# Gated linear cross-attention followed by a top-two mixture of experts

A Trainium2 kernel in Tile, and a series of changes to it. Each change is traced through the code, then its result is given.

For each of four batches the kernel builds key-value sums from context tiles, projects queries and gates, and adds the attention output to `xs`; `choose` picks two experts per token and `dispatch` scatters normalized token rows into one region per expert of the DRAM tensor `stream`. `run` loads tiles of 128 rows from `stream`, transposes them on VectorE, multiplies them by the chosen expert's weights on TensorE and scatters the results into `result`; 17 tiles run early, in the last batch, and up to 22 run late. `fetch`, `add` and `store` read the results back, weight them with `gates` and write the output. Matmuls keep program order on TensorE, most loads keep it on the sync queue, and tracked dependencies order the rest, except where `tc.declare_no_dep` exempts a pair or `behind` or `tc.issue_after` adds an edge. Work tiles rotate through small tags such as `qT` (four slots), `cT` (three) and the PSUM tag `mm` (six).

## The inputs

The reference program's inputs, by name, type and shape:

~~~text
x: float32 [4, 512, 512]
ctx_2048: float32 [4, 1024, 512]
L0_xattn_Wq: float32 [512, 512]
L0_xattn_Wg: float32 [512, 512]
L0_xattn_bg: float32 [512]
L0_xattn_Wkv: float32 [1024, 512]
L0_xattn_Wo: float32 [512, 512]
L0_ffn_Wr: float32 [512, 8]
L0_ffn_We: float32 [8, 512, 512]
L0_ffn_be: float32 [8, 512]
~~~

## The kernel

This version passes the check below.

~~~python
from contextlib import ExitStack, nullcontext
import concourse.bass as bass
import concourse.tile as tile
from concourse import mybir
from concourse._compat import with_exitstack
from concourse.bass import ds, ts
from concourse.masks import make_identity
F32 = mybir.dt.float32
I32 = mybir.dt.int32
U32 = mybir.dt.uint32
AF = mybir.ActivationFunctionType
ALU = mybir.AluOpType
AX = mybir.AxisListType
ET = mybir.EngineType
P = 128
B, L, S, D = 4, 512, 1024, 512
E, F = 8, 512
HD = 32
NC = D // P
NT = L // P
NS = S // P
LN_EPS = 1e-5
ATTN_EPS = 1e-6
BIG = 3.0e38
TOK = B * L
ROW = D + 2
CAP = TOK + P
SLOTS = E * CAP
EARLY = (2 * L * (B - 1) - E * (P - 1) + P - 1) // P
ALLT = (2 * TOK + E * (P - 1)) // P
LATE = ALLT - EARLY
SURE = LATE - 4
DONE_2 = E
DONE_3 = (2 * L * (B - 1) + E * (P - 1)) // P - EARLY
GROUPS = 3
@with_exitstack
def xattn_moe_kernel(
    ctx: ExitStack,
    tc: tile.TileContext,
    x: bass.AP,
    cT: bass.AP,
    wq: bass.AP,
    wg: bass.AP,
    bg: bass.AP,
    wkv: bass.AP,
    wo: bass.AP,
    wr: bass.AP,
    we: bass.AP,
    be: bass.AP,
    out: bass.AP,
):
    nc = tc.nc
    PSUM = bass.MemoryType.PSUM
    DRAM = bass.MemoryType.DRAM
    const = ctx.enter_context(tc.tile_pool(name="const", bufs=1))
    wpool = ctx.enter_context(tc.tile_pool(name="weights", bufs=1))
    xpool = ctx.enter_context(tc.tile_pool(name="x", bufs=B * NT))
    cpool = ctx.enter_context(tc.tile_pool(name="ctx", bufs=3))
    kvpool = ctx.enter_context(tc.tile_pool(name="kv", bufs=3))
    big = ctx.enter_context(tc.tile_pool(name="big", bufs=1))
    work = ctx.enter_context(tc.tile_pool(name="work", bufs=2))
    small = ctx.enter_context(tc.tile_pool(name="small", bufs=2))
    pmm = ctx.enter_context(tc.tile_pool(name="pmm", bufs=6, space=PSUM))
    pkv = ctx.enter_context(tc.tile_pool(name="pkv", bufs=1, space=PSUM))
    dram = ctx.enter_context(tc.tile_pool(name="dram", bufs=1, space=DRAM))
    stream = dram.tile([SLOTS + P, ROW], F32, name="stream")
    result = dram.tile([2 * TOK + LATE * P, F], F32, name="result")
    def matmul(**operands):
        tc.keep_in_program_order(nc.tensor.matmul(**operands))
    def transpose(dst, src):
        tc.keep_in_program_order(nc.tensor.transpose(dst, src, ident))
    latest = {}
    def load(dst, src):
        latest["load"] = nc.sync.dma_start(out=dst, in_=src)
        tc.keep_in_program_order(latest["load"])
    def load_ctx(b, s):
        t = cpool.tile([P, ROW], F32, tag="cT", name=f"cT_{b}_{s}")
        t = t[:, 0:D].rearrange("p (c n) -> p c n", n=P)
        load(t, cT[b, s])
        return t
    def load_x(b):
        tiles = []
        for t in range(NT):
            xt = xpool.tile([P, D], F32, tag="x", name=f"x_{b}_{t}")
            load(xt, x[b, t])
            tiles.append(xt)
        return tiles
    wkv_sb = wpool.tile([P, NC, 2 * D], F32, tag="wkv", name="wkv_sb")
    wq_sb = wpool.tile([P, NC, D], F32, tag="wq", name="wq_sb")
    wg_sb = wpool.tile([P, NC, D], F32, tag="wg", name="wg_sb")
    wo_sb = wpool.tile([P, NC, D], F32, tag="wo", name="wo_sb")
    wr_sb = wpool.tile([P, NC, E], F32, name="wr_sb")
    bg_sb = wpool.tile([P, NC], F32, name="bg_sb")
    we_sb = wpool.tile([P, E, NC, F], F32, name="we_sb")
    we_rows = we.rearrange("e (c f) i n -> e i f c n", f=HD)
    ctx_tiles = {}
    first = cpool.tile([P, ROW], F32, tag="cT", name="cT_0_0")
    ctx_tiles[0, 0] = first[:, 0:D].rearrange("p (c n) -> p c n", n=P)
    for half in range(2):
        for c in range(NC):
            if half == 0:
                tc.keep_in_program_order(
                    nc.scalar.dma_start(out=ctx_tiles[0, 0][:, c, :], in_=cT[0, 0, :, c, :])
                )
            load(wkv_sb[:, c, ts(half, D)], wkv[:, c, ts(half, D)])
        if half == 0:
            ctx_tiles[0, 1] = load_ctx(0, 1)
    ctx_tiles[0, 2] = load_ctx(0, 2)
    xs = {0: load_x(0)}
    turned = [(g, 0, g * HD, P - g * HD) for g in range(NC)]
    turned += [(g, P - g * HD, 0, g * HD) for g in range(1, NC)]
    wg_in = big.tile([P, NC, D], F32, tag="aT", name="wg_in")
    load(wg_in, wg)
    for g, a, b, n in turned:
        nc.gpsimd.tensor_copy(
            wg_sb[:, :, g * P + b : g * P + b + n], wg_in[:, :, g * P + a : g * P + a + n]
        )
        load(bg_sb[b : b + n, g : g + 1], bg[a : a + n, g : g + 1])
    load(wq_sb, wq)
    load(wr_sb, wr)
    for g, a, b, n in turned:
        load(wo_sb[b : b + n, g, :], wo[a : a + n, g, :])
    ident = const.tile([P, P], F32, name="ident")
    make_identity(nc, ident)
    eps_sb = const.tile([P, 1], F32, name="eps_sb")
    nc.gpsimd.memset(eps_sb, LN_EPS)
    rank = const.tile([P, NT, E], F32, name="rank")
    region = const.tile([P, NT, E], F32, name="region")
    for e in range(E):
        nc.gpsimd.memset(rank[:, :, e : e + 1], float(E - e))
        nc.gpsimd.memset(region[:, :, e : e + 1], float(CAP * e))
    h_kv = const.tile([P, NC, HD], F32, name="h_kv")
    h_ks = const.tile([P, NC, HD], F32, name="h_ks")
    nc.gpsimd.memset(h_ks, 0.0)
    spread = const.tile([P, NC, HD], F32, name="spread")
    nc.gpsimd.memset(spread, 1.0)
    for g in range(NC):
        r = slice(g * HD, (g + 1) * HD)
        for i in range(NC):
            o = (i + g) % NC
            nc.gpsimd.affine_select(
                out=spread[r, o, :], in_=spread[r, o, :], pattern=[[0, HD]],
                compare_op=ALU.is_equal, fill=0.0, base=-i, channel_multiplier=1,
            )
    ones = const.tile([P, P], F32, name="ones")
    nc.gpsimd.memset(ones, 1.0)
    before = const.tile([P, P], F32, name="before")
    nc.gpsimd.memset(before, 1.0)
    nc.gpsimd.affine_select(
        out=before, in_=before, pattern=[[1, P]], compare_op=ALU.is_gt, fill=0.0,
        base=0, channel_multiplier=-1,
    )
    def numbers(name, pattern, shape, base=0, channel=0, dtype=F32):
        t = const.tile(shape, dtype, name=name)
        nc.gpsimd.iota(
            t, pattern=pattern, base=base, channel_multiplier=channel,
            allow_small_or_imprecise_dtypes=True,
        )
        return t
    home = numbers("home", [[2 * P, B * NT]], [P, B * NT], channel=2)
    empty = const.tile([P, ROW], F32, name="empty")
    nc.gpsimd.memset(empty, 0.0)
    nc.gpsimd.memset(empty[:, D : D + 1], float(2 * SLOTS))
    unread = numbers("unread", [[P, LATE]], [P, LATE], base=2 * TOK, channel=1)
    expert_no = numbers("expert_no", [[0, GROUPS], [1, E]], [P, GROUPS, E])
    tile_no = numbers("tile_no", [[1, LATE]], [P, LATE])
    steps = numbers("steps", [[0, E], [P, TOK // P]], [P, E, TOK // P])
    def feature_map(dst, src):
        ex = work.tile([P, D], F32, tag="ex", name="ex")
        nc.vector.tensor_scalar(ex, src, 0.0, None, ALU.min)
        nc.scalar.activation(ex, ex, AF.Exp)
        nc.vector.scalar_tensor_tensor(dst, src, 0.0, ex, ALU.max, ALU.add)
    def layernorm_stats(tiles):
        mv = small.tile([P, NT, 2], F32, tag="mv", name="mv")
        for t in range(NT):
            st = small.tile([P, 6], F32, tag="st", name="st")
            nc.vector.bn_stats(st, tiles[t])
            nc.vector.bn_aggr(mv[:, t, :], st)
        rstd = small.tile([P, NT], F32, tag="rstd", name="rstd")
        nc.scalar.activation(rstd, mv[:, :, 1], AF.Sqrt, bias=eps_sb)
        nc.vector.reciprocal(rstd, rstd)
        return mv, rstd
    def normalize(dst, xt, t, mv, rstd):
        nc.vector.tensor_scalar(
            dst, xt, mv[:, t, 0:1], rstd[:, t : t + 1], ALU.subtract, ALU.mult
        )
    def transposed(dst, src):
        pt = pmm.tile([P, NC, P], F32, tag="mm", name="pt")
        for c in range(NC):
            transpose(pt[:, c, :], src[:, ts(c, P)])
        nc.scalar.copy(dst, pt)
    def normalized_T(xT, t, tiles, mv, rstd):
        xn = work.tile([P, D], F32, tag="ex", name="xn")
        normalize(xn, tiles[t], t, mv, rstd)
        transposed(xT[:, :, ts(t, P)], xn)
    def new_xT():
        return big.tile([P, NC, L], F32, tag="xT", name="xT")
    def half_tile(ct, half, name):
        ps = pmm.tile([P, D], F32, tag="mm", name=name)
        for c in range(NC):
            matmul(
                out=ps,
                lhsT=ct[:, c, :],
                rhs=wkv_sb[:, c, ts(half, D)],
                start=(c == 0),
                stop=(c == NC - 1),
            )
        return ps
    def keys(b, s):
        k = kvpool.tile([P, D], F32, tag="k", name=f"k_{b}_{s}")
        feature_map(k, half_tile(ctx_tiles[b, s], 0, "pk"))
        return k
    def values(b, s):
        pv = half_tile(ctx_tiles.pop((b, s)), 1, "pv")
        v = kvpool.tile([P, NC, P + 1], F32, tag="v", name=f"v_{b}_{s}", bufs=2)
        nc.gpsimd.memset(v[:, :, P : P + 1], 1.0)
        nc.scalar.copy(v[:, :, 0:P], pv.rearrange("p (g f) -> p g f", f=P))
        return v
    def kv_add(psum, s, k, v):
        for g in range(NC):
            matmul(
                out=psum[:, g, 0 : P + 1],
                lhsT=k[:, ts(g, P)],
                rhs=v[:, g, :],
                start=(s == 0 and g % 2 == 0),
                stop=(s == NS - 1),
                skip_group_check=True,
            )
    def kv_blocks(psum):
        for h in range(P // HD):
            r = slice(h * HD, (h + 1) * HD)
            nc.scalar.copy(h_kv[r], psum[r, :, r])
            nc.vector.tensor_copy(h_ks[r, :, h : h + 1], psum[r, :, P : P + 1])
    sums, pending, made = {}, {}, {}
    def kv_tiles(b, lo, hi, between=None, inside=None):
        for s in range(lo, hi):
            nxt = (b, s + 2) if s + 2 < NS else (b + 1, s + 2 - NS)
            if nxt[0] < B and nxt != (0, 2):
                ctx_tiles[nxt] = load_ctx(*nxt)
            if b in (1, 2) and s % 2 == 0:
                e = (b - 1) * E // 2 + s // 2
                for i in range(NC):
                    load(we_sb[ts(i, HD), e], we_rows[e, i])
            if (b, s) == (3, 0):
                load(stream[SLOTS : SLOTS + P, :], empty)
            if s == 0:
                sums[b] = pkv.tile([P, NC, 2 * P], F32, tag="kvs", name="kvs")
            k = made.pop(s) if s in made else keys(b, s)
            if (b, s) == (0, 0):
                made[1] = keys(0, 1)
            if inside is not None and s == lo:
                inside()
            v = values(b, s)
            if s > 0:
                kv_add(sums[b], s - 1, *pending[b])
            pending[b] = k, v
            if between is not None:
                between(s - lo)
        if hi == NS:
            kv_add(sums[b], NS - 1, *pending[b])
    def project(w, g, xT, name):
        ps = pmm.tile([P, L], F32, tag="mm", name=name)
        for c in range(NC):
            matmul(
                out=ps,
                lhsT=w[:, c, ts(g, P)],
                rhs=xT[:, c, :],
                start=(c == 0),
                stop=(c == NC - 1),
            )
        return ps
    def query(g, xT):
        qT = work.tile([P, L], F32, tag="qT", name="qT", bufs=NC)
        feature_map(qT, project(wq_sb, g, xT, "pq"))
        return qT
    def gate(g, xT, aT):
        pg = project(wg_sb, g, xT, "pg")
        nc.scalar.activation(aT[:, g, :], pg, AF.Sigmoid, bias=bg_sb[:, g : g + 1])
    def inverses(qTs):
        pd = pmm.tile([P, L], F32, tag="mm", name="pd")
        for g in range(NC):
            matmul(
                out=pd[ts(g, HD), :],
                lhsT=h_ks[:, g, :],
                rhs=qTs[g],
                start=True,
                stop=True,
                tile_position=(0, g * HD),
            )
        z = work.tile([P, L], F32, tag="z", name="z")
        nc.vector.tensor_scalar(z, pd, ATTN_EPS, None, ALU.add)
        nc.vector.reciprocal(z, z)
        return z
    def products(qTs, z, aT):
        pz = [pmm.tile([P, L], F32, tag="mm", name="pz") for _ in range(NC)]
        for g in range(NC):
            r = slice(g * HD, (g + 1) * HD)
            matmul(
                out=pz[g],
                lhsT=spread[r].rearrange("p o e -> p (o e)"),
                rhs=z[r, :],
                start=True,
                stop=True,
                tile_position=(g * HD, 0),
            )
        for groups in ((0, 1), (2, 3)):
            pn = {g: pmm.tile([P, L], F32, tag="mm", name="pn") for g in groups}
            for i in range(NC):
                for g in groups:
                    r = slice(i * HD, (i + 1) * HD)
                    o = (i + g) % NC * HD
                    matmul(
                        out=pn[g][o : o + HD, :],
                        lhsT=h_kv[r, g, :],
                        rhs=qTs[g][r, :],
                        start=True,
                        stop=True,
                        tile_position=(i * HD, o),
                    )
            if groups[0] == 0:
                for g in range(NC):
                    nc.vector.tensor_tensor(aT[:, g, :], pz[g], aT[:, g, :], ALU.mult)
            for g in groups:
                nc.vector.tensor_tensor(aT[:, g, :], pn[g], aT[:, g, :], ALU.mult)
            yield
    def attention_out(b, aT):
        for t in range(NT):
            po = pmm.tile([P, D], F32, tag="mm", name="po")
            for c in range(NC):
                matmul(
                    out=po,
                    lhsT=aT[:, c, ts(t, P)],
                    rhs=wo_sb[:, c, :],
                    start=(c == 0),
                    stop=(c == NC - 1),
                )
            nc.vector.tensor_tensor(xs[b][t], po, xs[b][t], ALU.add)
    written = {"stream": [], "result": []}
    def apart(dma, group, why):
        tc.declare_no_dep(dma.ins, group=group, reason=why)
        tc.add_to_no_dep_group(group, dma.ins)
        written[group].append(dma)
    def behind(dma, puts, why):
        for put in puts:
            tc.add_manual_dep(
                dma.ins,
                put.ins.name,
                mybir.DependencyInfo(mybir.DependencyClass.Sync, mybir.DependencyReason.DATA),
                reason=why,
            )
    gates = const.tile([P, B * NT, 2], F32, name="gates")
    seen = {0: const.tile([P, E], F32, name="seen")}
    nc.gpsimd.memset(seen[0], 0.0)
    counts = {}
    scatters = {}
    early_loads = []
    read_back = []
    full_already = "the tile is full of tokens of other batches"
    routed = {}
    def choose(b, mv, rstd):
        pl = pmm.tile([P, NT, E], F32, tag="mm", name="pl")
        rows, xTs = [], []
        for t in range(NT):
            row = work.tile([P, ROW], F32, tag="row", name="row", bufs=NT)
            normalize(row[:, 0:D], xs[b][t], t, mv, rstd)
            nc.gpsimd.tensor_copy(row[:, D : D + 1], home[:, b * NT + t : b * NT + t + 1])
            rows.append(row)
        def logits(t):
            for c in range(NC):
                matmul(
                    out=pl[:, t, :],
                    lhsT=xTs[t][:, c, :],
                    rhs=wr_sb[:, c, :],
                    start=(c == 0),
                    stop=(c == NC - 1),
                )
        for t in range(NT):
            xTs.append(work.tile([P, NC, P], F32, tag="z", name="x2T"))
            transposed(xTs[t], rows[t])
            if t > 0:
                logits(t - 1)
            yield
        logits(NT - 1)
        lg = small.tile([P, NT, E], F32, tag="lg", name="lg")
        nc.vector.tensor_copy(lg, pl)
        def largest(name):
            m = small.tile([P, NT, 1], F32, tag=f"m{name}", name=f"m{name}")
            hot = small.tile([P, NT, E], F32, tag=f"hot{name}", name=f"hot{name}")
            at = small.tile([P, NT, 1], F32, tag=f"at{name}", name=f"at{name}")
            nc.vector.tensor_reduce(m, lg, AX.X, ALU.max)
            nc.vector.tensor_tensor(hot, lg, m.to_broadcast([P, NT, E]), ALU.is_equal)
            nc.vector.tensor_tensor(hot, hot, rank, ALU.mult)
            nc.vector.tensor_reduce(at, hot, AX.X, ALU.max)
            nc.vector.tensor_tensor(hot, hot, at.to_broadcast([P, NT, E]), ALU.is_equal)
            return m, hot, at
        m1, hot1, first = largest("1")
        nc.vector.scalar_tensor_tensor(lg, hot1, -BIG, lg, ALU.mult, ALU.add)
        m2, hot2, _ = largest("2")
        routed[b] = rows, m1, hot1, first, m2, hot2
        yield
    def dispatch(b):
        rows, m1, hot1, first, m2, hot2 = routed.pop(b)
        both = small.tile([P, NT, E], F32, tag="both", name="both")
        nc.vector.tensor_tensor(both, hot1, hot2, ALU.add)
        acc = small.tile([P, NT + 1, E], F32, tag="acc", name="acc")
        nc.vector.tensor_copy(acc[:, 0, :], seen[b])
        for t in range(NT):
            nc.vector.tensor_tensor(acc[:, t + 1, :], acc[:, t, :], both[:, t, :], ALU.add)
        seen[b + 1] = const.tile([P, E], F32, name=f"seen{b + 1}")
        nc.vector.tensor_copy(seen[b + 1], acc[:, NT, :])
        pp = pmm.tile([P, 2 * NT + 1, E], F32, tag="mm", name="pp")
        matmul(
            out=pp[:, 0:NT, :], lhsT=before, rhs=both, start=True, stop=False
        )
        matmul(
            out=pp[:, 0:NT, :], lhsT=ones, rhs=acc[:, 0:NT, :], start=False, stop=True
        )
        matmul(
            out=pp[:, NT, :], lhsT=ones, rhs=acc[:, NT, :], start=True, stop=True
        )
        place = small.tile([P, NT, E], F32, tag="place", name="place")
        nc.vector.tensor_tensor(place, pp[:, 0:NT, :], region, ALU.add)
        counts[b] = const.tile([P, E], F32, name=f"counts{b}")
        nc.vector.tensor_copy(counts[b], pp[:, NT, :])
        slots = []
        for i, hot in enumerate((hot1, hot2)):
            at = small.tile([P, NT, 1], F32, tag=f"slotf{i}", name=f"slotf{i}")
            slot = small.tile([P, NT, 1], U32, tag=f"slot{i}", name=f"slot{i}")
            nc.vector.tensor_tensor(hot, hot, place, ALU.mult)
            nc.vector.tensor_reduce(at, hot, AX.X, ALU.add)
            nc.vector.tensor_copy(slot, at)
            slots.append(slot)
        scatters[b] = []
        for t in range(NT):
            nc.vector.tensor_copy(rows[t][:, D + 1 : D + 2], first[:, t, :])
            for i in range(2):
                put = nc.gpsimd.indirect_dma_start(
                    out=stream,
                    out_offset=bass.IndirectOffsetOnAxis(ap=slots[i][:, t, :], axis=0),
                    in_=rows[t],
                    in_offset=None,
                )
                apart(put, "stream", "each choice of each token has a row of its own")
                for tile_load in early_loads:
                    tc.declare_no_dep(put.ins, tile_load.ins, reason=full_already)
                scatters[b].append(put)
        e2 = small.tile([P, NT, 1], F32, tag="e2", name="e2")
        w1 = gates[:, ts(b, NT), 0:1]
        nc.vector.tensor_tensor(e2, m2, m1, ALU.subtract)
        nc.scalar.activation(e2, e2, AF.Exp)
        nc.vector.tensor_scalar(w1, e2, 1.0, None, ALU.add)
        nc.vector.reciprocal(w1, w1)
        nc.vector.tensor_tensor(gates[:, ts(b, NT), 1:2], e2, w1, ALU.mult)
    def per_expert(name):
        return const.tile([P, E], F32, name=name)
    def tiles_of(count, name):
        cmp = small.tile([P, E, TOK // P], F32, tag="cmp", name="cmp", bufs=1)
        of = count.rearrange("p (e o) -> p e o", o=1).to_broadcast([P, E, TOK // P])
        nc.vector.tensor_tensor(cmp, of, steps, ALU.is_gt)
        got = per_expert(name)
        nc.vector.tensor_reduce(
            got.rearrange("p (e o) -> p e o", o=1), cmp, AX.X, ALU.add
        )
        return got
    def spans(bounds, name):
        g = len(bounds) - 1
        first = const.tile([P, g, E], F32, name=f"first{name}")
        many = const.tile([P, g, E], F32, name=f"many{name}")
        upto = const.tile([P, g, E], F32, name=f"upto{name}")
        for i in range(g):
            nc.vector.tensor_copy(first[:, i, :], bounds[i])
            nc.vector.tensor_tensor(many[:, i, :], bounds[i + 1], bounds[i], ALU.subtract)
        nc.vector.tensor_copy(upto[:, :, 0:1], many[:, :, 0:1])
        for e in range(1, E):
            nc.vector.tensor_tensor(
                upto[:, :, e : e + 1], upto[:, :, e - 1 : e], many[:, :, e : e + 1], ALU.add
            )
        for i in range(1, g):
            nc.vector.tensor_scalar(
                upto[:, i, :], upto[:, i, :], upto[:, i - 1, E - 1 : E], None, ALU.add
            )
        return first, many, upto
    def listed(groups, n, name):
        first, many, upto = groups
        g = first.shape[1]
        s = g * E
        def temp(what):
            t = work.tile([P, LATE * GROUPS * E], F32, tag="ex", name=what)
            return t[:, 0 : n * s].rearrange("p (n s) -> p n s", s=s)
        def each(v):
            return v.rearrange("p (o g) e -> p o (g e)", o=1).to_broadcast([P, n, s])
        base = const.tile([P, g, E], F32, name=f"base{name}")
        nc.vector.tensor_tensor(base, first, upto, ALU.subtract)
        nc.vector.tensor_tensor(base, base, many, ALU.add)
        nc.vector.scalar_tensor_tensor(
            base, base, float(P),
            region[:, 0:1, :].to_broadcast([P, g, E]), ALU.mult, ALU.add,
        )
        over = temp("over")
        numbers_of = tile_no[:, 0:n].rearrange("p (n o) -> p n o", o=1)
        nc.vector.tensor_tensor(
            over, each(upto), numbers_of.to_broadcast([P, n, s]), ALU.is_le
        )
        row = const.tile([P, n], F32, name=f"row{name}")
        no = const.tile([P, n], F32, name=f"no{name}")
        nc.vector.tensor_scalar(row, over[:, :, s - 1], float(SLOTS), None, ALU.mult)
        nc.vector.scalar_tensor_tensor(
            row, tile_no[:, 0:n], float(P), row, ALU.mult, ALU.add
        )
        hot = temp("hot")
        nc.vector.tensor_scalar(
            hot[:, :, 0:1], over[:, :, 0:1], -1.0, 1.0, ALU.mult, ALU.add
        )
        nc.vector.tensor_tensor(
            hot[:, :, 1:s], over[:, :, 0 : s - 1], over[:, :, 1:s], ALU.subtract
        )
        got = small.tile([P, LATE, 1], F32, tag="got", name="got", bufs=1)[:, 0:n, :]
        nc.vector.tensor_tensor(over, hot, each(base), ALU.mult)
        nc.vector.tensor_reduce(got, over, AX.X, ALU.add)
        nc.vector.tensor_tensor(row, row, got[:, :, 0], ALU.add)
        nc.vector.tensor_scalar(row, row, float(SLOTS), None, ALU.min)
        nc.vector.tensor_tensor(over, hot, each(expert_no[:, 0:g, :]), ALU.mult)
        nc.vector.tensor_reduce(
            no.rearrange("p (n o) -> p n o", o=1), over, AX.X, ALU.add
        )
        ranked = const.tile([P, n], F32, name=f"ranked{name}")
        nc.vector.tensor_scalar(ranked, no, -1.0, float(E), ALU.mult, ALU.add)
        no_i = const.tile([P, n], I32, name=f"noi{name}")
        row_i = const.tile([P, n], I32, name=f"rowi{name}")
        nc.vector.tensor_copy(no_i, no)
        nc.vector.tensor_copy(row_i, row)
        return no_i, row_i, ranked
    def run(lists, lo, n, early):
        why = "clamped to the tiles of the streams and to the experts where it is computed"
        no_i, row_i, ranked = lists
        def rows(j):
            row = nc.values_load(
                row_i[0:1, j : j + 1], [ET.SP], min_val=0, max_val=SLOTS,
                skip_runtime_bounds_check_because=why,
            )
            if j % 5 < 3:
                xg = cpool.tile([P, ROW], F32, tag="cT", name="xg")
            else:
                xg = kvpool.tile([P, ROW], F32, tag="v", name="xg", bufs=2)
            of = small.tile([P, 2], F32, tag="of", name="of", bufs=8)
            rows_of = stream[ds(row, P), :]
            parts = []
            for i in range(NC):
                parts.append(
                    (
                        xg[ts(i, HD), 0:D].rearrange("t (j f) -> t j f", j=NC),
                        rows_of[:, ts(i, P)].rearrange("(j t) f -> t j f", t=HD),
                    )
                )
            parts.append((of, rows_of[:, D:ROW]))
            for dst, src in parts:
                load = nc.sync.dma_start(out=dst, in_=src)
                latest["load"] = load
                if early:
                    behind(load, written["stream"][: 2 * NT * (B - 1)], "tokens of the tile")
                    early_loads.append(load)
                    for put in scatters.get(B - 1, []):
                        tc.declare_no_dep(load.ins, put.ins, reason=full_already)
                else:
                    behind(load, written["stream"], "tokens of the tile")
            return xg, of
        def turned(j, xg, of):
            if early:
                xT = turned_rows[:, j % 4]
            else:
                xT = work.tile([P, NC, P], F32, tag="qT", name="xgT", bufs=NC)
            latest["turn"] = nc.vector.transpose(
                xT.rearrange("p c (j t) -> p j c t", t=HD),
                xg[:, 0:D].rearrange("p (j c f) -> p j c f", j=NC, f=HD),
            )
            return xT, of
        def expert(j, xT, of):
            no = nc.values_load(
                no_i[0:1, j : j + 1], [ET.PE, ET.DVE], min_val=0, max_val=E - 1,
                skip_runtime_bounds_check_because=why,
            )
            pe = pmm.tile([P, F], F32, tag="mm", name="pe")
            for c in range(NC):
                matmul(
                    out=pe,
                    lhsT=xT[:, c, :],
                    rhs=we_sb[:, ds(no, 1), c, :].rearrange("p o f -> p (o f)"),
                    start=(c == 0),
                    stop=(c == NC - 1),
                )
            y = kvpool.tile([P, F], F32, tag="k", name="y")
            latest["y"] = nc.vector.tensor_tensor(
                y, pe, be_sb[:, ds(no, 1), :].rearrange("p o f -> p (o f)"), ALU.add
            )
            home_i = small.tile([P, 1], U32, tag="to", name="to", bufs=8)
            at = small.tile([P, 1], F32, tag="at", name="at", bufs=8)
            nc.gpsimd.tensor_scalar(
                at, of[:, 1:2], ranked[:, j : j + 1], of[:, 0:1],
                ALU.is_equal, ALU.add,
            )
            nc.gpsimd.tensor_scalar(home_i, at, unread[:, j : j + 1], None, ALU.min)
            put = nc.gpsimd.indirect_dma_start(
                out=result,
                out_offset=bass.IndirectOffsetOnAxis(ap=home_i, axis=0),
                in_=y,
                in_offset=None,
            )
            apart(put, "result", "each choice has a row; rows without a token go unread")
            for got in read_back:
                tc.declare_no_dep(put.ins, got.ins, reason="no token of these is in the tile")
        loaded, ready = [], []
        if early:
            turned_rows = big.tile([P, 4, NC, P], F32, tag="xT", name="turned_rows")
        def ahead(j):
            if j + 5 < n:
                with tc.issue_after(latest["load"].ins) if latest else nullcontext():
                    loaded.append(rows(j + 5))
            if j + 3 >= lo and loaded:
                ready.append(turned(j + 3, *loaded.pop(0)))
        for j in range(lo - 5, lo):
            ahead(j)
        yield
        for j in range(lo, n):
            ahead(j)
            with tc.issue_after(latest["turn"].ins):
                expert(j, *ready.pop(0))
            yield
    xT = new_xT()
    kv_tiles(0, 0, 3)
    ln = layernorm_stats(xs[0])
    kv_tiles(0, 3, NS, lambda i: i < NT and normalized_T(xT, i, xs[0], *ln))
    kv_blocks(sums[0])
    for b in range(B):
        more = b + 1 < B
        qTs = [query(g, xT) for g in range(2)]
        if b > 0:
            dispatch(b - 1)
        qTs += [query(g, xT) for g in range(2, NC)]
        aT = big.tile([P, NC, L], F32, tag="aT", name="aT")
        gate(0, xT, aT)
        z = inverses(qTs)
        for g in range(1, NC):
            gate(g, xT, aT)
        if not more:
            whole = per_expert("whole")
            nc.vector.tensor_scalar(whole, counts[b - 1], float(1 - P), None, ALU.add)
            full = tiles_of(whole, "full")
            held = [tiles_of(counts[1], "held2"), tiles_of(counts[2], "held3")]
            none = per_expert("none")
            nc.vector.memset(none, 0.0)
            ahead = per_expert("ahead")
            nc.vector.tensor_tensor(ahead, held[0], full, ALU.min)
            early_groups = spans([none, ahead, full], "A")
            early_list = listed(early_groups, EARLY, "A")
            be_sb = wpool.tile([P, E, F], F32, tag="wkv", name="be_sb")
            load(
                be_sb.rearrange("p e f -> p (e f)"),
                be.rearrange("(o e) f -> o (e f)", o=1).to_broadcast([P, E * F]),
            )
            early = run(early_list, 0, EARLY, True)
            next(early)
        product = products(qTs, z, aT)
        next(product)
        if more:
            xs[b + 1] = load_x(b + 1)
            kv_tiles(b + 1, 0, NS // 2, inside=lambda: next(product))
        else:
            next(early)
            next(product)
            for _ in range(3):
                next(early)
        attention_out(b, aT)
        choice = choose(b, *layernorm_stats(xs[b]))
        if more:
            ln = layernorm_stats(xs[b + 1])
            xT = new_xT()
            def between(i):
                normalized_T(xT, i, xs[b + 1], *ln)
                next(choice)
            kv_tiles(b + 1, NS // 2, NS, between)
            next(choice)
            kv_blocks(sums[b + 1])
    for _ in range(2):
        next(early)
    for t in range(NT):
        next(choice)
        if t % 2:
            next(early)
    next(choice)
    for _ in range(2):
        next(early)
    dispatch(B - 1)
    for _ in early:
        pass
    _, many, upto = early_groups
    taken = const.tile([P, 2, E], F32, name="taken")
    nc.vector.tensor_tensor(taken, many, upto, ALU.subtract)
    nc.vector.tensor_scalar(taken, taken, float(EARLY), 0.0, ALU.add, ALU.max)
    nc.vector.tensor_tensor(taken, taken, many, ALU.min)
    bounds = [per_expert("done")]
    nc.vector.tensor_tensor(bounds[0], taken[:, 0, :], taken[:, 1, :], ALU.add)
    for count in (*held, tiles_of(counts[B - 1], "held4")):
        bounds.append(per_expert(f"bound{len(bounds)}"))
        nc.vector.tensor_tensor(bounds[-1], bounds[-2], count, ALU.max)
    late_groups = spans(bounds, "B")
    late_list = listed(late_groups, LATE, "B")
    late_i = const.tile([P, 1], I32, name="late_i")
    nc.vector.tensor_copy(late_i, late_groups[2][:, GROUPS - 1, E - 1 : E])
    ends = const.tile([P, E], I32, name="ends")
    nc.vector.tensor_tensor(ends, counts[B - 1], region[:, 0, :], ALU.add)
    for e in range(E):
        row = nc.values_load(
            ends[0:1, e : e + 1], [ET.Activation], min_val=0, max_val=SLOTS - P,
            skip_runtime_bounds_check_because="a region has room for all tokens",
        )
        fill = nc.scalar.dma_start(out=stream[ds(row, P), :], in_=empty)
        apart(fill, "stream", "rows behind the last token of a stream")
        for load in early_loads:
            tc.declare_no_dep(fill.ins, load.ins, reason="behind all tokens of the stream")
    flat = result[0 : 2 * TOK, :].rearrange("(t p i) f -> p t i f", p=P, i=2)
    homes = [(wpool, "wq"), (wpool, "wg"), (wpool, "wo"), (big, "xT"), (big, "aT")]
    fetched = {}
    def fetch(q, tiles, queue):
        pool, tag = homes[q % len(homes)]
        yt = pool.tile([P, 2, 2, F], F32, tag=tag, name=f"y_{q}")
        for u in range(2):
            load = queue.dma_start(out=yt[:, u], in_=flat[:, 2 * q + u])
            tc.keep_in_program_order(load)
            behind(load, written["result"][: EARLY + tiles], "results of the tokens")
            for put in written["result"][EARLY + tiles :]:
                tc.declare_no_dep(load.ins, put.ins, reason="no token of these is in the tile")
            read_back.append(load)
            fetched[2 * q + u] = yt[:, u]
    def add(t, weights):
        xt = xs[t // NT][t % NT]
        yt = fetched[t]
        for i in range(2):
            tc.keep_in_program_order(
                nc.vector.scalar_tensor_tensor(
                    xt, yt[:, 1 - i, :], weights[:, t, i : i + 1], xt, ALU.mult, ALU.add
                )
            )
    def store(t, queue):
        tc.keep_in_program_order(
            queue.dma_start(out=out[t // NT, t % NT], in_=xs[t // NT][t % NT])
        )
    gates_end = const.tile([P, B * NT, 2], F32, name="gates_end")
    at_step = {}
    first, last = 2 * NT, (B - 1) * NT
    for q in range(last // 2):
        step, tiles = (DONE_2 + 1, DONE_2) if q < first // 2 else (DONE_3 + 1, DONE_3)
        at_step.setdefault(step, []).append((fetch, q, tiles, nc.scalar))
    for t in range(last):
        step = (14, 15, 16, 16, 17)[t] if t < 5 else SURE
        at_step.setdefault(step, []).append((add, t, gates if t < 5 else gates_end))
        at_step.setdefault(min(step + 1, SURE), []).append((store, t, nc.scalar))
    def also(j):
        for what, *of in at_step.pop(j, []):
            what(*of)
    late = run(late_list, 0, SURE, False)
    next(late)
    for j, _ in enumerate(late):
        with tc.issue_after(latest["y"].ins):
            also(j)
    with tc.issue_after(latest["y"].ins):
        nc.vector.tensor_copy(gates_end, gates)
    many = nc.values_load(
        late_i[0:1, 0:1], min_val=0, max_val=LATE,
        skip_runtime_bounds_check_because="the streams hold no more tiles",
    )
    with tc.If(many > SURE):
        latest.clear()
        for _ in run(late_list, SURE, SURE + 1, False):
            pass
        with tc.If(many > SURE + 1):
            latest.clear()
            for _ in run(late_list, SURE + 1, LATE, False):
                pass
    latest.clear()
    for j in sorted(at_step):
        also(j)
    for q in range(last // 2, TOK // P // 2):
        fetch(q, LATE, nc.sync)
    for t in range(last, TOK // P):
        add(t, gates_end)
        store(t, nc.sync)
def kernel(**inputs):
    import numpy as _np
    import concourse.bacc as _bacc
    import concourse.tile as _tile
    from concourse.bass_utils import run_bass_kernel_spmd as _run
    a = {name: _np.asarray(v) for name, v in inputs.items()}
    def by_chunk(w):
        return w.T.reshape(NC, P, -1).transpose(1, 0, 2)
    laid = {
        "x": a["x"].reshape(B, NT, P, D),
        "cT": a["ctx_2048"].reshape(B, NS, P, NC, P).transpose(0, 1, 4, 3, 2),
        "wq": by_chunk(a["L0_xattn_Wq"]),
        "wg": by_chunk(a["L0_xattn_Wg"]),
        "bg": a["L0_xattn_bg"].reshape(NC, P).T,
        "wkv": by_chunk(a["L0_xattn_Wkv"]),
        "wo": by_chunk(a["L0_xattn_Wo"]),
        "wr": a["L0_ffn_Wr"].reshape(NC, P, E).transpose(1, 0, 2),
        "we": a["L0_ffn_We"].reshape(E, NC, P, F).transpose(0, 2, 1, 3),
        "be": a["L0_ffn_be"],
    }
    nc = _bacc.Bacc("TRN2", target_bir_lowering=False, num_devices=1)
    arrays, args = {}, []
    for name, v in laid.items():
        v = _np.ascontiguousarray(v)
        arrays[f"in_{name}_dram"] = v
        args.append(
            nc.dram_tensor(
                f"in_{name}_dram", v.shape, mybir.dt.from_np(v.dtype), kind="ExternalInput"
            ).ap()
        )
    args.append(nc.dram_tensor("out_0_dram", (B, NT, P, D), F32, kind="ExternalOutput").ap())
    with _tile.TileContext(nc) as tc:
        xattn_moe_kernel(tc, *args)
    r = _run(nc, [arrays], core_ids=[0])
    return r.results[0]["out_0_dram"].reshape(B, L, D)
~~~

## The check

Each version is built for the chip and then run in the instruction-level simulator with its race detector on. The run must end, and the outputs must be finite and agree with the reference within bounds. A version can fail by a data race (a PSUM bank conflict among them), a semaphore race, a deadlock, NaN or inf, wrong values, a read of memory that it has not written, or a refusal by the build. The simulator fills memory that was never written with NaN and refuses most reads of bytes that still belong to an earlier tile. Tile gives a tile its slot at its first write; tiles of one tag take their slots in the order in which the code first writes them, while other ready work may be reordered; a deadlock over slots is found when the kernel is built.

## Change 1, to the kernel above

~~~diff
--- before.py
+++ after.py
@@ -589,7 +589,7 @@
                     stop=(c == NC - 1),
                 )
             y = kvpool.tile([P, F], F32, tag="k", name="y")
-            latest["y"] = nc.vector.tensor_tensor(
+            nc.vector.tensor_tensor(
                 y, pe, be_sb[:, ds(no, 1), :].rearrange("p o f -> p (o f)"), ALU.add
             )
             home_i = small.tile([P, 1], U32, tag="to", name="to", bufs=8)
@@ -731,20 +731,19 @@
                 tc.declare_no_dep(load.ins, put.ins, reason="no token of these is in the tile")
             read_back.append(load)
             fetched[2 * q + u] = yt[:, u]
-    def add(t, weights):
+    def add(t):
         xt = xs[t // NT][t % NT]
         yt = fetched[t]
         for i in range(2):
             tc.keep_in_program_order(
                 nc.vector.scalar_tensor_tensor(
-                    xt, yt[:, 1 - i, :], weights[:, t, i : i + 1], xt, ALU.mult, ALU.add
+                    xt, yt[:, 1 - i, :], gates[:, t, i : i + 1], xt, ALU.mult, ALU.add
                 )
             )
     def store(t, queue):
         tc.keep_in_program_order(
             queue.dma_start(out=out[t // NT, t % NT], in_=xs[t // NT][t % NT])
         )
-    gates_end = const.tile([P, B * NT, 2], F32, name="gates_end")
     at_step = {}
     first, last = 2 * NT, (B - 1) * NT
     for q in range(last // 2):
@@ -752,7 +751,7 @@
         at_step.setdefault(step, []).append((fetch, q, tiles, nc.scalar))
     for t in range(last):
         step = (14, 15, 16, 16, 17)[t] if t < 5 else SURE
-        at_step.setdefault(step, []).append((add, t, gates if t < 5 else gates_end))
+        at_step.setdefault(step, []).append((add, t))
         at_step.setdefault(min(step + 1, SURE), []).append((store, t, nc.scalar))
     def also(j):
         for what, *of in at_step.pop(j, []):
@@ -760,10 +759,7 @@
     late = run(late_list, 0, SURE, False)
     next(late)
     for j, _ in enumerate(late):
-        with tc.issue_after(latest["y"].ins):
-            also(j)
-    with tc.issue_after(latest["y"].ins):
-        nc.vector.tensor_copy(gates_end, gates)
+        also(j)
     many = nc.values_load(
         late_i[0:1, 0:1], min_val=0, max_val=LATE,
         skip_runtime_bounds_check_because="the streams hold no more tiles",
@@ -782,7 +778,7 @@
     for q in range(last // 2, TOK // P // 2):
         fetch(q, LATE, nc.sync)
     for t in range(last, TOK // P):
-        add(t, gates_end)
+        add(t)
         store(t, nc.sync)
 def kernel(**inputs):
     import numpy as _np
~~~

The change drops the `tc.issue_after(latest["y"].ins)` edges around `also(j)` and removes `gates_end`, so every `add` reads `gates` directly and no `issue_after` edge places it behind a `y`. Two things are to be checked: whether no `add` can stand on the vector queue ahead of a `y` that its own fetch waits for, and whether each `add` reads `gates` only after `dispatch` has written that batch's columns.

`add(t)` reads `fetched[t]`, which a DMA of `fetch` writes. That DMA carries `behind(load, written["result"][: EARLY + tiles], "results of the tokens")`. The adds inside the loop are t = 0 to 4, so q is 0 to 2, `tiles` is 8, and the fetch waits for 17 + 8 = 25 scatters, each of which reads its own `y`. The path from `y` to scatter to fetch to add consists of real dependencies, so no add can be placed ahead of any of these 25, and a later add has the same path from the scatters that its own fetch names. A later `y` may stand behind an add, but its scatter is exempt from the fetch through `written["result"][EARLY + tiles :]` or `read_back`, so no path leads back. `fetch(5)` reuses the `wq` slot of `fetch(0)`, whose readers `add(0)` and `add(1)` wait for `fetch(0)` and for no later fetch.

`dispatch(b)` writes `gates[:, ts(b, NT), ...]` with three vector instructions. All four calls, `dispatch(B - 1)` included, are traced before the first add at step 14, so each add has a tracked read-after-write on them. Nothing writes `gates` afterwards, and no remaining line reads `latest["y"]`.

Verdict: it passes the check.

Result: the version passed the check.

## Change 2, on top of change 1

~~~diff
--- before.py
+++ after.py
@@ -94,14 +94,9 @@
     we_sb = wpool.tile([P, E, NC, F], F32, name="we_sb")
     we_rows = we.rearrange("e (c f) i n -> e i f c n", f=HD)
     ctx_tiles = {}
-    first = cpool.tile([P, ROW], F32, tag="cT", name="cT_0_0")
-    ctx_tiles[0, 0] = first[:, 0:D].rearrange("p (c n) -> p c n", n=P)
+    ctx_tiles[0, 0] = load_ctx(0, 0)
     for half in range(2):
         for c in range(NC):
-            if half == 0:
-                tc.keep_in_program_order(
-                    nc.scalar.dma_start(out=ctx_tiles[0, 0][:, c, :], in_=cT[0, 0, :, c, :])
-                )
             load(wkv_sb[:, c, ts(half, D)], wkv[:, c, ts(half, D)])
         if half == 0:
             ctx_tiles[0, 1] = load_ctx(0, 1)
@@ -232,7 +227,7 @@
             nc.scalar.copy(h_kv[r], psum[r, :, r])
             nc.vector.tensor_copy(h_ks[r, :, h : h + 1], psum[r, :, P : P + 1])
     sums, pending, made = {}, {}, {}
-    def kv_tiles(b, lo, hi, between=None, inside=None):
+    def kv_tiles(b, lo, hi, between=None):
         for s in range(lo, hi):
             nxt = (b, s + 2) if s + 2 < NS else (b + 1, s + 2 - NS)
             if nxt[0] < B and nxt != (0, 2):
@@ -248,8 +243,6 @@
             k = made.pop(s) if s in made else keys(b, s)
             if (b, s) == (0, 0):
                 made[1] = keys(0, 1)
-            if inside is not None and s == lo:
-                inside()
             v = values(b, s)
             if s > 0:
                 kv_add(sums[b], s - 1, *pending[b])
@@ -317,12 +310,9 @@
                         stop=True,
                         tile_position=(i * HD, o),
                     )
-            if groups[0] == 0:
-                for g in range(NC):
-                    nc.vector.tensor_tensor(aT[:, g, :], pz[g], aT[:, g, :], ALU.mult)
             for g in groups:
+                nc.vector.tensor_tensor(aT[:, g, :], pz[g], aT[:, g, :], ALU.mult)
                 nc.vector.tensor_tensor(aT[:, g, :], pn[g], aT[:, g, :], ALU.mult)
-            yield
     def attention_out(b, aT):
         for t in range(NT):
             po = pmm.tile([P, D], F32, tag="mm", name="po")
@@ -564,11 +554,8 @@
                 else:
                     behind(load, written["stream"], "tokens of the tile")
             return xg, of
-        def turned(j, xg, of):
-            if early:
-                xT = turned_rows[:, j % 4]
-            else:
-                xT = work.tile([P, NC, P], F32, tag="qT", name="xgT", bufs=NC)
+        def turned(xg, of):
+            xT = work.tile([P, NC, P], F32, tag="qT", name="xgT", bufs=NC)
             latest["turn"] = nc.vector.transpose(
                 xT.rearrange("p c (j t) -> p j c t", t=HD),
                 xg[:, 0:D].rearrange("p (j c f) -> p j c f", j=NC, f=HD),
@@ -609,14 +596,12 @@
             for got in read_back:
                 tc.declare_no_dep(put.ins, got.ins, reason="no token of these is in the tile")
         loaded, ready = [], []
-        if early:
-            turned_rows = big.tile([P, 4, NC, P], F32, tag="xT", name="turned_rows")
         def ahead(j):
             if j + 5 < n:
                 with tc.issue_after(latest["load"].ins) if latest else nullcontext():
                     loaded.append(rows(j + 5))
             if j + 3 >= lo and loaded:
-                ready.append(turned(j + 3, *loaded.pop(0)))
+                ready.append(turned(*loaded.pop(0)))
         for j in range(lo - 5, lo):
             ahead(j)
         yield
@@ -659,15 +644,12 @@
             )
             early = run(early_list, 0, EARLY, True)
             next(early)
-        product = products(qTs, z, aT)
-        next(product)
+        products(qTs, z, aT)
         if more:
             xs[b + 1] = load_x(b + 1)
-            kv_tiles(b + 1, 0, NS // 2, inside=lambda: next(product))
+            kv_tiles(b + 1, 0, NS // 2)
         else:
-            next(early)
-            next(product)
-            for _ in range(3):
+            for _ in range(4):
                 next(early)
         attention_out(b, aT)
         choice = choose(b, *layernorm_stats(xs[b]))
@@ -740,19 +722,20 @@
                     xt, yt[:, 1 - i, :], gates[:, t, i : i + 1], xt, ALU.mult, ALU.add
                 )
             )
-    def store(t, queue):
+    def store(t):
         tc.keep_in_program_order(
-            queue.dma_start(out=out[t // NT, t % NT], in_=xs[t // NT][t % NT])
+            nc.scalar.dma_start(out=out[t // NT, t % NT], in_=xs[t // NT][t % NT])
         )
     at_step = {}
     first, last = 2 * NT, (B - 1) * NT
-    for q in range(last // 2):
-        step, tiles = (DONE_2 + 1, DONE_2) if q < first // 2 else (DONE_3 + 1, DONE_3)
-        at_step.setdefault(step, []).append((fetch, q, tiles, nc.scalar))
+    for q in range(first // 2):
+        at_step.setdefault(DONE_2 + 2 + q, []).append((fetch, q, DONE_2, nc.scalar))
+    for q in range(first // 2, last // 2):
+        at_step.setdefault(DONE_3 + 2, []).append((fetch, q, DONE_3, nc.scalar))
     for t in range(last):
-        step = (14, 15, 16, 16, 17)[t] if t < 5 else SURE
+        step = DONE_2 + 3 + t if DONE_2 + 3 + t < SURE - 1 else SURE
         at_step.setdefault(step, []).append((add, t))
-        at_step.setdefault(min(step + 1, SURE), []).append((store, t, nc.scalar))
+        at_step.setdefault(max(step + 1, DONE_2 + 5) if step < SURE else SURE, []).append((store, t))
     def also(j):
         for what, *of in at_step.pop(j, []):
             what(*of)
@@ -779,7 +762,7 @@
         fetch(q, LATE, nc.sync)
     for t in range(last, TOK // P):
         add(t)
-        store(t, nc.sync)
+        store(t)
 def kernel(**inputs):
     import numpy as _np
     import concourse.bacc as _bacc
~~~

The change makes `products` one plain call, puts the early `xT` tiles under tag `qT`, loads `cT_0_0` whole, and respaces the fetches, adds and stores. Two things are to be checked: whether the `qT` slots that `turned` needs are released by matmuls not waiting on those tiles, and whether each `add` in `at_step` follows its fetch and frees the `homes` slot for reuse.

In the last batch `qTs` occupies the four `qT` slots. The first `next(early)` traces the transposes of expert tiles 0, 1 and 2, and then `products(qTs, z, aT)` runs whole. Its matmuls read `z`, `spread`, `h_kv` and `qTs`, none of them a transposed expert tile, and all precede the matmuls of `expert(0)` on TensorE. Four `pz` and two `pn` fill the six `mm` slots; the products for g = 0 and 1 free four, which serve the second pair of `pn`. All four `qT` slots thus become free for tiles 0 to 3. `expert(0)` follows the transpose of tile 3 and then frees tile 0's slot for tile 4, so a window of four tiles fits four slots.

`fetch(q)` for q = 0 to 3 stands at steps 10 to 13, and `add(t)` for t = 0 to 5 at 11 to 16, each after `fetch(t // 2)`. `fetch(5)` at step 16 reuses `wq`, read by `add(0)` and `add(1)` at steps 11 and 12. `fetch(6)` and `fetch(7)` reuse `wg` and `wo`, read by adds 2 to 5. Every store comes after its add.

Verdict: it passes the check.

Result: the version passed the check.

## Change 3, on top of change 2

~~~diff
--- before.py
+++ after.py
@@ -94,9 +94,14 @@
     we_sb = wpool.tile([P, E, NC, F], F32, name="we_sb")
     we_rows = we.rearrange("e (c f) i n -> e i f c n", f=HD)
     ctx_tiles = {}
-    ctx_tiles[0, 0] = load_ctx(0, 0)
+    first = cpool.tile([P, ROW], F32, tag="cT", name="cT_0_0")
+    ctx_tiles[0, 0] = first[:, 0:D].rearrange("p (c n) -> p c n", n=P)
     for half in range(2):
         for c in range(NC):
+            if half == 0:
+                tc.keep_in_program_order(
+                    nc.scalar.dma_start(out=ctx_tiles[0, 0][:, c, :], in_=cT[0, 0, :, c, :])
+                )
             load(wkv_sb[:, c, ts(half, D)], wkv[:, c, ts(half, D)])
         if half == 0:
             ctx_tiles[0, 1] = load_ctx(0, 1)
@@ -227,7 +232,7 @@
             nc.scalar.copy(h_kv[r], psum[r, :, r])
             nc.vector.tensor_copy(h_ks[r, :, h : h + 1], psum[r, :, P : P + 1])
     sums, pending, made = {}, {}, {}
-    def kv_tiles(b, lo, hi, between=None):
+    def kv_tiles(b, lo, hi, between=None, inside=None):
         for s in range(lo, hi):
             nxt = (b, s + 2) if s + 2 < NS else (b + 1, s + 2 - NS)
             if nxt[0] < B and nxt != (0, 2):
@@ -243,6 +248,8 @@
             k = made.pop(s) if s in made else keys(b, s)
             if (b, s) == (0, 0):
                 made[1] = keys(0, 1)
+            if inside is not None and s == lo:
+                inside()
             v = values(b, s)
             if s > 0:
                 kv_add(sums[b], s - 1, *pending[b])
@@ -310,9 +317,12 @@
                         stop=True,
                         tile_position=(i * HD, o),
                     )
+            if groups[0] == 0:
+                for g in range(NC):
+                    nc.vector.tensor_tensor(aT[:, g, :], pz[g], aT[:, g, :], ALU.mult)
             for g in groups:
-                nc.vector.tensor_tensor(aT[:, g, :], pz[g], aT[:, g, :], ALU.mult)
                 nc.vector.tensor_tensor(aT[:, g, :], pn[g], aT[:, g, :], ALU.mult)
+            yield
     def attention_out(b, aT):
         for t in range(NT):
             po = pmm.tile([P, D], F32, tag="mm", name="po")
@@ -644,12 +654,15 @@
             )
             early = run(early_list, 0, EARLY, True)
             next(early)
-        products(qTs, z, aT)
+        product = products(qTs, z, aT)
+        next(product)
         if more:
             xs[b + 1] = load_x(b + 1)
-            kv_tiles(b + 1, 0, NS // 2)
+            kv_tiles(b + 1, 0, NS // 2, inside=lambda: next(product))
         else:
-            for _ in range(4):
+            next(early)
+            next(product)
+            for _ in range(3):
                 next(early)
         attention_out(b, aT)
         choice = choose(b, *layernorm_stats(xs[b]))
~~~

The change makes `products` a generator again, with the first early expert or the next batch's keys between its halves, and splits the `cT_0_0` load over the scalar queue. Two things are to be checked: whether the second half of `products` can release its `qT` slots without waiting on `expert(0)`, and whether the `pmm` slots rotate in the new order of first writes.

In the last batch `qTs` holds all four `qT` slots, and the first `next(early)` traces the transposes of expert tiles 0, 1 and 2 into that tag. The first half of `products` finishes with `qTs[0]` and `qTs[1]`, whose slots go to tiles 0 and 1. `qTs[2]` and `qTs[3]` are last read by the second half, which is traced after `expert(0)`; `matmul` keeps program order, so it stands behind the matmuls of `expert(0)`.

Those matmuls address `we_sb[:, ds(no, 1), c, :]`. `no` is loaded for `[ET.PE, ET.DVE]` under `tc.issue_after(latest["turn"].ins)`, and `latest["turn"]` is then the transpose of tile 3, which follows tile 2 in the tag. Tile 2 finds four slots taken: two free up behind `expert(0)`, one by `expert(0)`, one by `expert(1)`. The circle is closed. The `xg` of tile 2 keeps one `cT` slot, tiles 5 and 6 take the other two, and tile 7 waits too.

The `mm` slots do rotate: six products into `aT` free four `pz` and two `pn`, leaving room for `pe` and two more `pn`. The `qT` circle alone stops the build.

Verdict: it deadlocks.

Result: the version deadlocked.

~~~text
DeadlockException: Deadlock detected!
Tile xgT_2314 (needed by I-2315, InstStreamTranspose from kernel.py::569) is waiting for a slot of tag 'qT' of pool 'work' (bufs=4); all of that tag's slots are held by qT_2145, qT_2155, xgT_2290, xgT_2302.
Tile xg_2415 (needed by I-2417, InstDMACopy from kernel.py::557) is waiting for a slot of tag 'cT' of pool 'ctx' (bufs=3); all of that tag's slots are held by xg_2283, xg_2343, xg_2385.
If the tiles on a line above must be live at the same time, raise bufs= for their tag or give some of them another tag.
  line 810, in kernel: with _tile.TileContext(nc) as tc:
~~~

## Change 4, on top of change 2

~~~diff
--- before.py
+++ after.py
@@ -285,19 +285,19 @@
         nc.vector.reciprocal(z, z)
         return z
     def products(qTs, z, aT):
-        pz = [pmm.tile([P, L], F32, tag="mm", name="pz") for _ in range(NC)]
-        for g in range(NC):
-            r = slice(g * HD, (g + 1) * HD)
-            matmul(
-                out=pz[g],
-                lhsT=spread[r].rearrange("p o e -> p (o e)"),
-                rhs=z[r, :],
-                start=True,
-                stop=True,
-                tile_position=(g * HD, 0),
-            )
         for groups in ((0, 1), (2, 3)):
+            pz = {g: pmm.tile([P, L], F32, tag="mm", name="pz") for g in groups}
             pn = {g: pmm.tile([P, L], F32, tag="mm", name="pn") for g in groups}
+            for g in groups:
+                r = slice(g * HD, (g + 1) * HD)
+                matmul(
+                    out=pz[g],
+                    lhsT=spread[r].rearrange("p o e -> p (o e)"),
+                    rhs=z[r, :],
+                    start=True,
+                    stop=True,
+                    tile_position=(g * HD, 0),
+                )
             for i in range(NC):
                 for g in groups:
                     r = slice(i * HD, (i + 1) * HD)
~~~

The change moves the allocation and matmuls of `pz` into the group loop of `products`, so that each pass makes two `pz` and two `pn` tiles. Two things are to be checked: whether the second pass gets its `pmm` slots from tiles whose readers do not wait on that pass, and whether each `pz[g]` is written from the right rows of `spread` and `z` before `aT` uses it.

Each pass of `products` now takes two `pz` and two `pn` out of six `mm` slots. When the second pass begins, two slots lie outside the first pass, held at most by query, gate, `pd` or `pp` tiles whose readers are `feature_map`, the Sigmoid activations, the `tensor_scalar` into `z` and the vector instructions of `dispatch` that write `place` and `counts`. The second pair of `pz` is written first and can use these two. The second pair of `pn` uses slots of the first pass, released by the products into `aT` for g = 0 and 1, which read nothing from the second pass. Both passes stay ahead of `expert(0)` on TensorE, so all four `qTs` are released before any expert matmul must run.

For each g, `r` is again rows 32g to 32g + 31. `inverses` fills `z` from `pd[ts(g, HD), :]`, so `z[r, :]` holds group g, and `spread[r]` sends its row i to columns of block `(i + g) % NC`, the block that `pn[g]` uses for the same i. `start=True` with a single matmul writes the whole of `pz[g]`. The multiplication into `aT[:, g, :]` comes later in the same pass and depends on that matmul.

Verdict: it passes the check.

Result: the version passed the check.

## Change 5, on top of change 1

~~~diff
--- before.py
+++ after.py
@@ -564,11 +564,8 @@
                 else:
                     behind(load, written["stream"], "tokens of the tile")
             return xg, of
-        def turned(j, xg, of):
-            if early:
-                xT = turned_rows[:, j % 4]
-            else:
-                xT = work.tile([P, NC, P], F32, tag="qT", name="xgT", bufs=NC)
+        def turned(xg, of):
+            xT = work.tile([P, NC, P], F32, tag="qT", name="xgT", bufs=NC)
             latest["turn"] = nc.vector.transpose(
                 xT.rearrange("p c (j t) -> p j c t", t=HD),
                 xg[:, 0:D].rearrange("p (j c f) -> p j c f", j=NC, f=HD),
@@ -616,7 +613,7 @@
                 with tc.issue_after(latest["load"].ins) if latest else nullcontext():
                     loaded.append(rows(j + 5))
             if j + 3 >= lo and loaded:
-                ready.append(turned(j + 3, *loaded.pop(0)))
+                ready.append(turned(*loaded.pop(0)))
         for j in range(lo - 5, lo):
             ahead(j)
         yield
@@ -740,19 +737,20 @@
                     xt, yt[:, 1 - i, :], gates[:, t, i : i + 1], xt, ALU.mult, ALU.add
                 )
             )
-    def store(t, queue):
+    def store(t):
         tc.keep_in_program_order(
-            queue.dma_start(out=out[t // NT, t % NT], in_=xs[t // NT][t % NT])
+            nc.scalar.dma_start(out=out[t // NT, t % NT], in_=xs[t // NT][t % NT])
         )
     at_step = {}
     first, last = 2 * NT, (B - 1) * NT
-    for q in range(last // 2):
-        step, tiles = (DONE_2 + 1, DONE_2) if q < first // 2 else (DONE_3 + 1, DONE_3)
-        at_step.setdefault(step, []).append((fetch, q, tiles, nc.scalar))
+    for q in range(first // 2):
+        at_step.setdefault(DONE_2 + 2 + q, []).append((fetch, q, DONE_2, nc.scalar))
+    for q in range(first // 2, last // 2):
+        at_step.setdefault(DONE_3 + 2, []).append((fetch, q, DONE_3, nc.scalar))
     for t in range(last):
-        step = (14, 15, 16, 16, 17)[t] if t < 5 else SURE
+        step = DONE_2 + 3 + t if DONE_2 + 3 + t < SURE - 1 else SURE
         at_step.setdefault(step, []).append((add, t))
-        at_step.setdefault(min(step + 1, SURE), []).append((store, t, nc.scalar))
+        at_step.setdefault(max(step + 1, DONE_2 + 5) if step < SURE else SURE, []).append((store, t))
     def also(j):
         for what, *of in at_step.pop(j, []):
             what(*of)
@@ -779,7 +777,7 @@
         fetch(q, LATE, nc.sync)
     for t in range(last, TOK // P):
         add(t)
-        store(t, nc.sync)
+        store(t)
 def kernel(**inputs):
     import numpy as _np
     import concourse.bacc as _bacc
~~~

The change puts the early `xT` tiles under tag `qT` instead of in `turned_rows`, and respaces the fetches, adds and stores in `at_step`. Two things are to be checked: whether the `qT` slots are released by `products` matmuls that do not wait on the `expert` issued between its halves, and whether each `add` follows its fetch and frees its `homes` slot in time.

`qTs` fills the four `qT` slots when the first `next(early)` traces the transposes of expert tiles 0, 1 and 2 into the same tag. The first `next(product)` traces the last reads of `qTs[0]` and `qTs[1]`, so tiles 0 and 1 get slots. The next call, `next(early)`, traces the transpose of tile 3 and `expert(0)`; only then does `next(product)` trace the last reads of `qTs[2]` and `qTs[3]`. TensorE keeps program order, so these follow the matmuls of `expert(0)`.

`expert(0)` loads `no` for `[ET.PE, ET.DVE]` inside `tc.issue_after(latest["turn"].ins)`, behind the transpose of tile 3, and its matmuls use `ds(no, 1)`. Tile 3 follows tile 2 in the tag. Tile 2 waits while `qTs[2]`, `qTs[3]`, tile 0 and tile 1 hold the four slots, and each is released by or behind `expert(0)`. So it waits for itself, and its `xg` keeps a `cT` slot that tile 7 needs.

The respacing holds: `add(0)` and `add(1)` at steps 11 and 12 follow `fetch(0)` at 10 and free `wq` before `fetch(5)` at 16. The build still stops at the `qT` circle.

Verdict: it deadlocks.

Result: the version deadlocked.

~~~text
DeadlockException: Deadlock detected!
Tile xgT_2315 (needed by I-2316, InstStreamTranspose from kernel.py::569) is waiting for a slot of tag 'qT' of pool 'work' (bufs=4); all of that tag's slots are held by qT_2145, qT_2155, xgT_2291, xgT_2303.
Tile xg_2416 (needed by I-2418, InstDMACopy from kernel.py::557) is waiting for a slot of tag 'cT' of pool 'ctx' (bufs=3); all of that tag's slots are held by xg_2284, xg_2344, xg_2386.
If the tiles on a line above must be live at the same time, raise bufs= for their tag or give some of them another tag.
  line 812, in kernel: with _tile.TileContext(nc) as tc:
~~~
